# A change to a kernel

A Trainium2 kernel in raw Bass. Each change is traced through the code before it is run; then its result is given, and at the end why.

## The kernel

This version passes the check below. Parts that the changes do not touch are left out, as marked.

~~~python
from contextlib import ExitStack
import numpy as np
import concourse.bass as bass
import concourse.mybir as mybir
F32 = mybir.dt.float32
BF16 = mybir.dt.bfloat16
I32 = mybir.dt.int32
U32 = mybir.dt.uint32
ALU = mybir.AluOpType
ACT = mybir.ActivationFunctionType
AX = mybir.AxisListType.X
P = 128
BATCH, SEQ, D = 16, 256, 128
T = BATCH * SEQ
NT = T // P
QT = SEQ // P
LN_EPS = 1e-5
NEG = -9e15
E0, I0, IS0 = 8, 512, 1024
CAP = 5 * T // 4 // E0
CT = CAP // P
SLOTS = E0 * CAP
HALF = CAP // 2
RMS_EPS = float(np.finfo(np.float32).eps)
GT = 4
NG = NT // GT
BIG = 3e38
NH, HD = 16, 8
SLOPES = [float(np.float32(2.0 ** (-0.5 * (i + 1)))) for i in range(NH)]
MAX_BIAS = 8.0
PARTS = 3
TILE = 32
HG = P // TILE
KROWS = PARTS * PARTS * HD
LIN = KROWS
MROW = LIN + 2 * PARTS
KALL = MROW + PARTS
FULL = 4
CLAMPED = 9
RING = 4
QK_SCALE = float(HD) ** -0.5
E1, I1, GD = 8, 512, 16
TILES = NT + E1
ROW = D + 4
NO_TOKEN = 1 << 20
W_ALL = 2 * I1 + I1 // P + D
EXP_LAG = 25
PRENORM, NORM, TURN, HT, QKV, QK_COPY, VALUES = -37, -34, -30, -29, -26, -25, -19
SPLIT_MAX, TURN_MAX, COPY_MAX = NH + 1, NH + 3, NH + 4
BACK = NH - 1 + EXP_LAG + 5
TURN_0, DIVIDE_0, TURN_1, DIVIDE_1 = BACK, BACK + 1, BACK + 3, BACK + 4
TURN_OUT, COPY_OUT, OUT, RESIDUAL = BACK + 6, BACK + 7, BACK + 9, BACK + 10
FIRST_SLOT, LAST_SLOT = PRENORM, NH * (BATCH - 1) + RESIDUAL + 1
def bf16_parts(value):
    parts, rest = [], np.float32(value)
    for _ in range(PARTS):
        bits = int(np.array(rest, np.float32).view(np.uint32))
        bits = (bits + 0x7FFF + ((bits >> 16) & 1)) & 0xFFFF0000
        part = np.array(bits, np.uint32).view(np.float32)
        parts.append(float(part))
# ... lines 61 to 73 left out
def alive(b, n):
    return not isinstance(b, int) or 0 <= b < n
def pipelined(eng, step, n, lag, peel=2, places=2, ahead=0):
    for b in range(peel):
        step(b, b % places)
    with eng.Fori(peel // places, (n - ahead) // places) as i:
        for k in range(places):
            step(places * i + k, k)
    for b in range(n - ahead, n + lag):
        step(b, b % places)
# ... lines 84 to 87 left out
def _build(nc, t, ctx):
    def sb(name, shape, dt=F32):
        return ctx.enter_context(nc.sbuf_tensor(name, shape, dt))
    def sem(name):
        return ctx.enter_context(nc.semaphore(name))
    bank = [ctx.enter_context(nc.psum_tensor(f"bank{n}", [P, 512], F32)) for n in range(8)]
    x = sb("x", [P, NT, D])
    ident = sb("ident", [P, P])
    stats = sb("stats", [P, NT, 6])
    mean = sb("mean", [P, NT])
    var = sb("var", [P, NT])
    rstd = sb("rstd", [P, NT])
    ln_tmp = sb("ln_tmp", [P, 4, NT])
# ... lines 101 to 109 stand in the diff
    spare_slot = sb("spare_slot", [P, NT, 2])
    ones_t = sb("ones_t", [P, NT])
    rt = [sb(f"rt{k}", [P, NT, E0])[:] for k in range(6)]
    rs = [sb(f"rs{k}", [P, NT])[:] for k in range(8)]
    tile_rs = sb("tile_rs", [P, 3, E1])
    owner = sb("owner", [P, TILES])[:]
    oh = sb("oh", [P, 2, NT, E0])[:]
    picked_b = sb("picked_b", [P, NT, E0], BF16)[:]
    alibi = sb("alibi", [P, NH, SEQ + P])
    w3 = sb("w3", [P, 3 * D])
    w_out = sb("w_out", [P, D])
    bqk = sb("bqk", [P, 2])
    bv = sb("bv", [P, D])
    bo = sb("bo", [P, D])
    w_redT = sb("w_redT", [GD, D])
    wgT = sb("wgT", [GD, E1])
    wg_all = sb("wg_all", [P, E1, GD])
    w_gate = sb("w_gate", [P, E1])
    inv_norm = sb("inv_norm", [P, E1])
    half = sb("half", [P, E1])
    tile_no = sb("tile_no", [P, TILES, E1])
    empty_row = sb("empty_row", [P, ROW])
    send5_slot = sb("send5_slot", [P, 4, 1], U32)
    slot5 = sb("slot5", [P, NT], U32)
# ... lines 134 to 140 stand in the diff
    ARENA = 37190
    arena = sb("arena", [P, ARENA])
    used = [0]
    def carve(shape, dt=F32):
        n = int(np.prod(shape[1:])) * (2 if dt == BF16 else 4) // 4
        a = arena[:, used[0]:used[0] + n]
        used[0] += n
        assert used[0] <= ARENA, used
        if dt != F32:
            a = a.bitcast(dt)
        if len(shape) > 2:
            names = "abcde"[:len(shape) - 1]
            a = a.rearrange(f"p ({' '.join(names)}) -> p {' '.join(names)}",
                            **{n: m for n, m in zip(names[1:], shape[2:])})
        return a
# ... lines 156 to 172 left out
    xf = carve([P, NT, D])
    xfT = carve([P, T])
    h4 = carve([P, 2, GT, D])
    xf_tile = carve([P, 2, GT * P])
    w_router = carve([P, E0])
    w_sg = carve([P, IS0])
    w_su = carve([P, IS0])
    w_sd = carve([P, IS0 // P, D])
    sil = carve([P, 2, GT * P])
# ... lines 182 to 193 stand in the diff
    qs = carve([P, RING, NH, SEQ], BF16)
    ks = carve([P, RING, NH, SEQ], BF16)
    given = carve([P, 2, 2 * QT, D])
    bn3 = carve([P, 2, QT, 6])
    mv = carve([P, 2, QT, 3])
    rstd3 = carve([P, 2, QT])
    h3 = carve([P, 2, QT, D])
    hT3 = carve([P, SEQ])
    qkf = carve([P, 2, SEQ])
# ... lines 203 to 230 left out
    send5 = carve([P, 4, ROW])
    xr = carve([P, 4, ROW])
# ... lines 233 to 254 left out
    s_read = sem("s_read")
    mask_a = sem("mask_a")
    mask_b = sem("mask_b")
    mask_done = sem("mask_done")
    max_done = sem("max_done")
    exp_done = sem("exp_done")
    pT_tr = sem("pT_tr")
    pT_done = sem("pT_done")
    pv_mm = sem("pv_mm")
# ... lines 264 to 270 stand in the diff
    h4_done = sem("h4_done")
    xf_done = sem("xf_done")
    tr4_done = sem("tr4_done")
    xfT_done = sem("xfT_done")
    xft_done = sem("xft_done")
    router_mm = sem("router_mm")
    d12_done = sem("d12_done")
    e2_done = sem("e2_done")
    picked = sem("picked")
# ... lines 280 to 284 left out
    sent = [sem(f"sent{k}") for k in range(4)]
# ... lines 286 to 288 left out
    down_mm = sem("down_mm")
    down_read = sem("down_read")
    ew_in = [sem(f"ew_in{k}") for k in range(2)]
    xg_in = [sem(f"xg_in{k}") for k in range(2)]
    xg_tr = sem("xg_tr")
    xgT_done = sem("xgT_done")
    eo_out = [sem(f"eo_out{k}") for k in range(2)]
    x_dram = t["L0_attn_x"].rearrange("b (u p) d -> p (b u) d", p=P)
    out_dram = t["out"].rearrange("b (u p) d -> p (b u) d", p=P)
# ... lines 298 to 304 stand in the diff
    st_a = sem("st_a")
    st_b = sem("st_b")
    var3_done = sem("var3_done")
    rstd3_done = sem("rstd3_done")
    h3_done = sem("h3_done")
    tr3 = sem("tr3")
    hT3_done = sem("hT3_done")
    qk3_mm = sem("qk3_mm")
    v3_mm = sem("v3_mm")
# ... lines 314 to 361 left out
    sent5 = [sem(f"sent5{k}") for k in range(4)]
    xr_in = [sem(f"xr_in{k}") for k in range(4)]
    hj_done = sem("hj_done")
    own_done = sem("own_done")
    trj = sem("trj")
    hjT_done = sem("hjT_done")
    up_mm = sem("up_mm")
    gelu_done = sem("gelu_done")
    down5_mm = sem("down5_mm")
# ... lines 371 to 378 stand in the diff
    def wait_apart(eng, *waits):
        for s, v in waits:
            eng.wait_ge(s, v)
            eng.sem_inc(waits_met, 1)
    block = ctx.enter_context(nc.Block())
    def psum_T(p):
        return bank[0][:, 256 * p:256 * p + 256]
    def psum_V(p):
        return bank[2][:, 256 * p:256 * p + 256]
    @block.sync
    def _(sp):
# ... lines 390 to 393 left out
        for dst, src in ((w3[:], t["w3"]), (w_out[:], t["w_out"]), (bqk[:], t["bqk"]),
                         (bv[:], t["bv"].partition_broadcast(P)), (bo[:], t["bo"].partition_broadcast(P))):
            sp.dma_start(dst, src).then_inc(w3_in, 16)
        sp.dma_start(w_router, t["L0_ffn_router_w"]).then_inc(w_router_in, 16)
        sp.dma_start(w_sg, t["L0_ffn_sg"]).then_inc(w_shared_in, 16)
        sp.dma_start(w_su, t["L0_ffn_su"]).then_inc(w_shared_in, 16)
        sp.dma_start(w_sd, t["L0_ffn_sd"].rearrange("(c p) d -> p c d", p=P)).then_inc(w_shared_in, 16)
        for dst, src in ((w_redT[:], t["w_redT"]), (wgT[:], t["wgT"]), (wg_all[:], t["wg"].partition_broadcast(P))):
            sp.dma_start(dst, src).then_inc(gate_in, 16)
# ... lines 403 to 414 stand in the diff
            sp.dma_start(w_eg[:, p], t["L0_ffn_rg"][bass.ds(e, 1)].rearrange("a d f -> d (a f)")).then_inc(ew_in[p], 16)
            sp.dma_start(w_eu[:, p], t["L0_ffn_ru"][bass.ds(e, 1)].rearrange("a d f -> d (a f)")).then_inc(ew_in[p], 16)
            sp.dma_start(w_ed[:, p], t["L0_ffn_rd"][bass.ds(e, 1)].rearrange("a (c f) d -> f (a c) d", f=P)).then_inc(ew_in[p], 16)
        def load_expert(e, p):
# ... lines 419 to 436 stand in the diff
            wait_apart(sp, (parts_out[c % 2], 16 * (c // 2 + 1)), *([(st3_mm, NH * (c - RING + 1))] if c >= RING else []))
            rows = part_dram[c % 2].rearrange("w a (d h) t -> w (a d) h t", d=HD)
            for a in range(PARTS):
                r = PARTS * HD * a
# ... lines 441 to 462 stand in the diff
            at = (0, I1, 2 * I1)[n]
            sp.dma_start(w_all[:, :, at:at + width], t[name]).then_inc(w_all_in, 16)
        sp.dma_start(w_all[:, :, 2 * I1 + I1 // P:W_ALL], t["b2"].partition_broadcast(P)).then_inc(w_all_in, 16)
        def sorted_rows(j, p):
            if alive(j - 4, TILES):
                sp.wait_ge(rj_done, j - 3)
            sp.dma_start(xr[:, p], sorted_dram[bass.ds(P * j, P)]).then_inc(xr_in[p], 16)
        for k in range(4):
            sp.wait_ge(sent5[k], 16 * NT // 4)
        pipelined(sp, sorted_rows, TILES, 0, 4, 4)
# ... lines 473 to 475 left out
    def _(pool):
        nc.gpsimd.memset(ident[:], 0.0).then_inc(const_zero, 1)
        nc.gpsimd.memset(keep[:], 1.0).then_inc(const_zero, 1)
        nc.gpsimd.memset(minus_half[:], -0.5).then_inc(const_zero, 1)
        pool.wait_ge(const_zero, 3)
        nc.gpsimd.affine_select(out=ident[:], in_=ident[:], compare_op=ALU.not_equal, fill=1.0, base=0,
                                pattern=[[-1, P]], channel_multiplier=1).then_inc(const_done, 1)
        nc.gpsimd.affine_select(out=keep[:], in_=keep[:], compare_op=ALU.is_ge, fill=0.0, base=0,
                                pattern=[[-P, QT], [1, SEQ]], channel_multiplier=-1).then_inc(const_done, 1)
# ... lines 485 to 491 stand in the diff
        nc.gpsimd.affine_select(out=upper[:], in_=ones_b[:], compare_op=ALU.is_gt, fill=0.0, base=0,
                                pattern=[[1, P]], channel_multiplier=-1)
        nc.gpsimd.iota(iota_e[:], pattern=[[0, NT], [1, E0]], base=0, channel_multiplier=0,
                       allow_small_or_imprecise_dtypes=True)
        nc.gpsimd.iota(spare_slot[:], pattern=[[2 * P, NT], [1, 2]], base=SLOTS, channel_multiplier=2,
                       allow_small_or_imprecise_dtypes=True).then_inc(const_done, 1)
        nc.gpsimd.memset(empty_row[:], 0.0).then_inc(empty_set, 1)
        pool.wait_ge(empty_set, 1)
        nc.gpsimd.memset(empty_row[:, D:D + 1], float(NO_TOKEN)).then_inc(empty_set, 1)
        nc.gpsimd.memset(half[:], 0.5)
        nc.gpsimd.iota(tile_no[:], pattern=[[1, TILES], [0, E1]], base=0, channel_multiplier=0,
                       allow_small_or_imprecise_dtypes=True)
        nc.gpsimd.iota(token_no[:], pattern=[[P, NT]], base=0, channel_multiplier=1,
                       allow_small_or_imprecise_dtypes=True).then_inc(const_done, 1)
        rsqrt(0)
        nc.gpsimd.iota(alibi[:, 0, :], pattern=[[-1, SEQ + P]], base=P, channel_multiplier=1,
                       allow_small_or_imprecise_dtypes=True).then_inc(alibi_done, 1)
# ... lines 509 to 513 left out
                    nc.gpsimd.memset(slope_row[:, NH * a + h:NH * a + h + 1], v)
        nc.gpsimd.tensor_copy(ident_b[:], ident[:]).then_inc(slope_set, 1)
        rsqrt(1)
        pool.wait_ge(ms_done, 1)
        nc.gpsimd.tensor_tensor(r_rms, r_rms, minus_half[:], ALU.pow).then_inc(rms_done, 1)
        def keep_rows(g, p):
            wait_apart(pool, (h4_done, g + 1))
            nc.gpsimd.tensor_copy(xf[:, bass.ds(GT * g, GT), :], h4[:, p]).then_inc(xf_done, 1)
        pipelined(pool, keep_rows, NG, 0)
        def send(i):
# ... lines 524 to 536 stand in the diff
        with pool.Fori(1, NT // 4) as i:
            send(i)
        strip_steps = [0]
        def strip(ins):
            strip_steps[0] += 1
            ins.then_inc(strip_step, 1)
            wait_apart(pool, (strip_step, strip_steps[0]))
        def bias_strips():
            pool.wait_ge(slope_in, 16)
            strip(nc.gpsimd.iota(rel, pattern=[[1, SEQ + P]], base=-P, channel_multiplier=-1, allow_small_or_imprecise_dtypes=True))
            for h in range(CLAMPED):
# ... lines 548 to 552 left out
                else:
                    parts = [strip_b[:, STRIP[h] + a, :] for a in range(n)]
                    f, r, src = bias_f[:, 0:SEQ], bias_r[:, 0:SEQ], rel[:, P:P + SEQ]
                    strip(nc.gpsimd.tensor_scalar(f, src, -SLOPES[h], MAX_BIAS, ALU.mult, ALU.add))
                    strip(nc.gpsimd.tensor_scalar(f, f, 0.0, None, ALU.min))
                strip(nc.gpsimd.tensor_copy(parts[0], f))
                if n == PARTS:
                    strip(nc.gpsimd.tensor_tensor(r, f, parts[0], ALU.subtract))
                    strip(nc.gpsimd.tensor_copy(parts[1], r))
                    strip(nc.gpsimd.tensor_tensor(parts[2], r, parts[1], ALU.subtract))
            n = PARTS * NH
            strip(nc.gpsimd.memset(one_row[0:n], 1.0))
            strip(nc.gpsimd.iota(rel[0:n, 0:SEQ], pattern=[[1, SEQ]], base=0, channel_multiplier=0, allow_small_or_imprecise_dtypes=True))
            strip(nc.gpsimd.tensor_copy(q_row[0:n], rel[0:n, 0:SEQ]))
# ... lines 567 to 581 stand in the diff
        def parts(c):
            wait_apart(pool, (qk3_done, c + 1), *([(parts_out[(c - 1) % 2], 16 * ((c - 1) // 2 + 1))] if c >= 1 else []))
            nc.gpsimd.tensor_copy(part[:, :, 0, :], qkf).then_inc(split, 1)
            wait_apart(pool, (split, 3 * c + 1))
            nc.gpsimd.tensor_tensor(qkf, qkf, part[:, :, 0, :], ALU.subtract).then_inc(split, 1)
            wait_apart(pool, (split, 3 * c + 2))
# ... lines 588 to 604 stand in the diff
        def send_sorted(i):
            for k in range(4):
                if not isinstance(i, int):
                    pool.wait_ge(sent5[k], 16 * i)
                nc.gpsimd.tensor_copy(send5[:, k, 0:D], x[:, 4 * i + k, :])
                nc.gpsimd.tensor_copy(send5[:, k, D:ROW], extra[:, 4 * i + k, :])
                nc.gpsimd.tensor_copy(send5_slot[:, k, :], slot5[:, bass.ds(4 * i + k, 1)]).then_inc(staged5, 1)
            wait_apart(pool, (staged5, 4 * i + 4))
            for k in range(4):
                nc.gpsimd.indirect_dma_start(out=sorted_dram, out_offset=bass.IndirectOffsetOnAxis(ap=send5_slot[:, k, :], axis=0),
                                             in_=send5[:, k, :], in_offset=None).then_inc(sent5[k], 16)
        def store(j, p):
            wait_apart(pool, (rj_done, j + 1))
            nc.gpsimd.indirect_dma_start(out=out_rows, out_offset=bass.IndirectOffsetOnAxis(ap=token[:, p, :], axis=0),
                                         in_=rj[:, p, :], in_offset=None, bounds_check=T - 1,
                                         oob_is_err=False).then_inc(stored[p], 16)
        pool.wait_ge(slots5_done, 1)
        pool.wait_ge(prefill5, 16)
        send_sorted(0)
        with pool.Fori(1, NT // 4) as i:
            send_sorted(i)
        pipelined(pool, store, TILES, 0)
    chain = [0]
# ... lines 628 to 634 stand in the diff
            chain[0] += 1
            ins.then_inc(dve_chain, 1)
            dve.wait_ge(dve_chain, chain[0])
        def norm_stats():
            m0, m1 = stats[:, :, 1], stats[:, :, 4]
            v0, v1 = stats[:, :, 2], stats[:, :, 5]
            link(nc.vector.tensor_tensor(ln_tmp[:, 0, :], m0, m1, ALU.add))
            nc.vector.tensor_scalar(mean[:], ln_tmp[:, 0, :], 0.5, None, ALU.mult)
            link(nc.vector.tensor_tensor(ln_tmp[:, 1, :], m0, m1, ALU.subtract))
            link(nc.vector.tensor_tensor(ln_tmp[:, 2, :], ln_tmp[:, 1, :], ln_tmp[:, 1, :], ALU.mult))
            nc.vector.tensor_tensor(ln_tmp[:, 3, :], v0, v1, ALU.add)
            link(nc.vector.tensor_scalar(ln_tmp[:, 2, :], ln_tmp[:, 2, :], D / 4.0, None, ALU.mult))
            link(nc.vector.tensor_tensor(ln_tmp[:, 3, :], ln_tmp[:, 2, :], ln_tmp[:, 3, :], ALU.add))
            nc.vector.tensor_scalar(var[:], ln_tmp[:, 3, :], 1.0 / D, LN_EPS, ALU.mult,
                                    ALU.add).then_inc(var_done, 1)
# ... lines 650 to 663 left out
        def step(b, p):
            if alive(b, BATCH):
                if not isinstance(b, int) or b >= 2:
                    dve.wait_ge(tr_done, b - 1)
                for u in range(QT):
                    last = nc.vector.tensor_scalar(h[:, p, u, :], x[:, 2 * b + u, :], mean[:, bass.ds(2 * b + u, 1)],
                                                   rstd[:, bass.ds(2 * b + u, 1)], ALU.subtract, ALU.mult)
                last.then_inc(ln_done, 1)
            c, q = b - 3, 1 - p
            if alive(c, BATCH):
# ... lines 674 to 677 left out
                for u in range(QT):
                    nc.vector.scalar_tensor_tensor(out=x[:, 2 * c + u, :], in0=bank[6 + q][:, P * u:P * u + P],
                                                   scalar=rinv[:, q, u:u + 1], in1=x[:, 2 * c + u, :],
                                                   op0=ALU.mult, op1=ALU.add).then_inc(att_done, 1)
# ... lines 682 to 685 left out
            if alive(c, BATCH):
# ... lines 687 to 689 left out
                nc.vector.scalar_tensor_tensor(out=scores[:, q], in0=bank[3 + q][:].rearrange("p (u k) -> p u k", u=QT),
                                               scalar=float(D) ** -0.5, in1=keep[:], op0=ALU.mult,
# ... lines 692 to 696 left out
                for u in range(QT):
                    last = nc.vector.tensor_tensor_reduce(scores[:, q, u, :], scores[:, q, u, :], zeros_masked[:, u, :],
                                                          -1.0, 3e38, ALU.add, ALU.min, negmax[:, q, u:u + 1])
                last.then_inc(mask_done, 1)
        pipelined(dve, step, BATCH, 3, 4)
# ... lines 702 to 708 left out
        nc.vector.tensor_scalar(r_rms, ln_tmp[:, 0, :], RMS_EPS, None, ALU.add).then_inc(ms_done, 1)
        def norm4(g, p):
            if alive(g, NG):
# ... lines 712 to 714 left out
                for j in range(GT):
                    last = nc.vector.tensor_scalar(h4[:, p, j, :], x[:, GT * g + j, :], mean[:, bass.ds(GT * g + j, 1)],
                                                   rstd[:, bass.ds(GT * g + j, 1)], ALU.subtract, ALU.mult)
# ... lines 718 to 725 left out
        pipelined(dve, norm4, NG, 1, 4)
        def first_max(values, n, onehot, index, best):
            eq, cand = rt[4], rt[5]
            link(nc.vector.tensor_reduce(best, values, AX, ALU.max))
            link(nc.vector.tensor_tensor(eq, values, best.unsqueeze(2).to_broadcast([P, NT, E0]), ALU.is_equal))
            link(nc.vector.scalar_tensor_tensor(out=cand, in0=eq, scalar=-float(E0), in1=iota_e[:], op0=ALU.mult, op1=ALU.add))
            link(nc.vector.tensor_reduce(index, cand, AX, ALU.min))
            link(nc.vector.tensor_scalar(index, index, float(E0), None, ALU.add))
            link(nc.vector.tensor_tensor(onehot, iota_e[:], index.unsqueeze(2).to_broadcast([P, NT, E0]), ALU.is_equal))
        def ranks(out, counted):
            totals, upto = rt[4], rt[5]
            dve.wait_ge(counted, 1)
            link(nc.vector.tensor_copy(totals, bank[7][:, 256:512].rearrange("p (t e) -> p t e", e=E0)))
            for e in range(E0):
                last = nc.vector.tensor_tensor_scan(upto[:, :, e], ones_t[:], totals[:, :, e], 0.0, ALU.mult, ALU.add)
            link(last)
            link(nc.vector.tensor_tensor(out, upto, totals, ALU.subtract))
            link(nc.vector.tensor_tensor(out, out, bank[7][:, 0:256].rearrange("p (t e) -> p t e", e=E0), ALU.add))
# ... lines 744 to 747 left out
        link(nc.vector.tensor_tensor(logits, bank[6][:, 0:256].rearrange("p (t e) -> p t e", e=E0),
                                     r_rms.unsqueeze(2).to_broadcast([P, NT, E0]), ALU.mult))
        first_max(logits, 0, oh[:, 0], rs[0], rs[1])
        link(nc.vector.scalar_tensor_tensor(out=rest, in0=oh[:, 0], scalar=-BIG, in1=logits, op0=ALU.mult, op1=ALU.add))
        first_max(rest, 1, oh[:, 1], rs[2], rs[3])
        nc.vector.tensor_tensor(rs[4], rs[3], rs[1], ALU.subtract).then_inc(d12_done, 1)
        nc.vector.tensor_tensor(picked_b, oh[:, 0], oh[:, 1], ALU.add).then_inc(picked, 1)
        dve.wait_ge(e2_done, 1)
        link(nc.vector.tensor_scalar(rs[6], rs[5], 1.0, None, ALU.add))
        link(nc.vector.reciprocal(rs[7], rs[6]))
        weight = rk[0]
        nc.vector.tensor_copy(weight[:, :, 0], rs[7])
        link(nc.vector.tensor_tensor(weight[:, :, 1], rs[5], rs[7], ALU.mult))
        ranks(rank, count_mm)
        mine = rk[1]
# ... lines 763 to 781 stand in the diff
            dve.wait_ge(sil_done, n + 1)
            if free is not None:
                dve.wait_ge(down_mm, free)
            nc.vector.tensor_tensor(out, sil[:, k, 0:out.shape[1]], bank[4 + k][:, 0:out.shape[1]], ALU.mult).then_inc(hid_done, 1)
        def shared(g, p):
            for c in range(8):
                if alive(g, NG):
                    product(8 * g + c, c % 2, hidden[:, p, c, :], g - 1 if alive(g - 2, NG) else None)
                d, q = g - 1, 1 - p
                if c == 4 and alive(d, NG):
                    dve.wait_ge(down_mm, d + 1)
                    xs = x[:, bass.ds(GT * d, GT), :]
                    nc.vector.tensor_tensor(xs, bank[6 + q][:].rearrange("p (j d) -> p j d", d=D), xs, ALU.add).then_inc(down_read, 1)
        pipelined(dve, shared, NG, 1, 4)
        def routed(s, p):
            e, q = s - 1, 1 - p
            for k in range(8):
                if alive(e, E0):
                    c, half = k // 2, k % 2
                    product(8 * NG + 8 * e + k, half, hidden_e(q)[:, c, HALF * half:HALF * half + HALF], NG + e - 1 if alive(e - 2, E0) else NG)
                d = s - 2
                if k == 4 and alive(d, E0):
                    dve.wait_ge(down_mm, NG + d + 1)
                    if alive(d - 2, E0):
                        dve.wait_ge(eo_out[p], eo_count(d, p))
                    nc.vector.tensor_copy(eo[:, p, 0:4, :], bank[6][:].rearrange("p (j d) -> p j d", d=D))
                    nc.vector.tensor_copy(eo[:, p, 4, :], bank[7][:, 0:P]).then_inc(down_read, 1)
        pipelined(dve, routed, E0, 2, 4)
        dve.wait_ge(w3_in, 80)
        link(nc.vector.tensor_scalar(bqk[:, 0:1], bqk[:, 0:1], QK_SCALE, None, ALU.mult))
# ... lines 812 to 818 stand in the diff
                for u in range(QT):
                    last = nc.vector.scalar_tensor_tensor(out=x[:, 2 * c + u, :], in0=given[:, p, 2 * u + k, :],
                                                          scalar=gate_w[:, 2 * c + u, k:k + 1], in1=x[:, 2 * c + u, :],
                                                          op0=ALU.mult, op1=ALU.add)
                    if k == 0:
                        last.then_inc(comb_a, 1)
            last.then_inc(comb_done, 1)
            wait_apart(dve, (comb_done, c + 1), *([(rstd3_done, c - 1)] if c >= 2 else []))
            for u in range(QT):
# ... lines 828 to 834 left out
            nc.vector.tensor_scalar(mv[:, p, :, 2], mv[:, p, :, 1], LN_EPS, None, ALU.add).then_inc(var3_done, 1)
# ... lines 836 to 843 left out
        def values(c):
# ... lines 845 to 847 left out
            for u in range(QT):
                last = nc.vector.tensor_tensor(v3[:, c % RING, u, :, 0:HD], bank[6][:, SEQ + D * u:SEQ + D * u + D].rearrange("p (h d) -> p h d", d=HD),
                                               bv[:].rearrange("p (h d) -> p h d", d=HD), ALU.add)
            last.then_inc(v3_done, 1)
        def row_max(n):
# ... lines 853 to 856 left out
            for u in range(QT):
                last = nc.vector.tensor_tensor_reduce(biased[n % 2 * QT + u], bank[n % 2][:, SEQ * u:SEQ * u + SEQ],
                                                      alibi[:, h, P * (1 - u):P * (1 - u) + SEQ], -1.0, BIG,
                                                      ALU.add, ALU.min, nmax3[:, c % 2, u, h:h + 1])
# ... lines 861 to 871 left out
        def divide(e, u):
# ... lines 873 to 878 left out
            nc.vector.tensor_tensor(o3[:, u].rearrange("p (h d) -> p h d", d=HD), sums[:, :, 0:HD],
                                    rinv3[:, u].unsqueeze(2).to_broadcast([P, NH, HD]), ALU.mult).then_inc(o3_done, 1)
        def residual(e):
            dve.wait_ge(out3_mm, e + 1)
            xs = x[:, QT * e:QT * e + QT, :]
            nc.vector.tensor_tensor(xs, bank[5][:, 0:SEQ].rearrange("p (u d) -> p u d", d=D), xs, ALU.add).then_inc(res3_a, 1)
            dve.wait_ge(res3_a, 2 * e + 1)
            nc.vector.tensor_tensor(xs, xs, bo[:].unsqueeze(1).to_broadcast([P, QT, D]), ALU.add).then_inc(res3_a, 1)
# ... lines 887 to 912 left out
        nc.vector.tensor_reduce(inv_norm[:], wg_all[:], AX, ALU.add).then_inc(sq_done, 1)
# ... lines 914 to 919 left out
        def norm5(g, p):
            if alive(g, NG):
                if alive(g - 2, NG):
                    dve.wait_ge(tr5, g - 1)
                for j in range(GT):
                    last = nc.vector.tensor_scalar(h5[:, p, j, :], x[:, GT * g + j, :], mean[:, bass.ds(GT * g + j, 1)],
                                                   rstd[:, bass.ds(GT * g + j, 1)], ALU.subtract, ALU.mult)
# ... lines 927 to 933 left out
        pipelined(dve, norm5, NG, 1, 4)
        dve.wait_ge(router5_mm, NG)
        logits, less, rank = rt[0], rt[1], rt[2]
        link(nc.vector.tensor_tensor(logits, bank[6][:, 0:256].rearrange("p (t e) -> p t e", e=E1),
                                     inv_norm[:].unsqueeze(1).to_broadcast([P, NT, E1]), ALU.mult))
        first_max(logits, 0, oh[:, 0], rs[0], rs[1])
        nc.vector.tensor_copy(picked_b, oh[:, 0]).then_inc(picked5, 1)
        nc.vector.tensor_tensor(less, logits, rs[1].unsqueeze(2).to_broadcast([P, NT, E1]), ALU.subtract).then_inc(less_done, 1)
        ranks(rank, count5_mm)
        counts, first, upto = tile_rs[:, 0], tile_rs[:, 1], tile_rs[:, 2]
        link(nc.vector.tensor_scalar(counts, rt[5][:, NT - 1, :], float(P - 1), None, ALU.add))
# ... lines 945 to 947 left out
        link(nc.vector.tensor_tensor_scan(upto, ones_t[:, 0:E1], counts, 0.0, ALU.mult, ALU.add))
        link(nc.vector.tensor_tensor(first, upto, counts, ALU.subtract))
        link(nc.vector.tensor_scalar(upto, first, float(P), None, ALU.mult))
        link(nc.vector.tensor_tensor(rank, rank, upto.unsqueeze(1).to_broadcast([P, NT, E1]), ALU.add))
        link(nc.vector.tensor_tensor(rank, rank, oh[:, 0], ALU.mult))
        link(nc.vector.tensor_reduce(rs[2], rank, AX, ALU.add))
        nc.vector.tensor_copy(slot5[:], rs[2])
        tiles = tile_no[:]
        link(nc.vector.tensor_tensor(tiles, tiles, first.unsqueeze(1).to_broadcast([P, TILES, E1]), ALU.is_ge))
        link(nc.vector.tensor_reduce(owner, tiles, AX, ALU.add))
        nc.vector.tensor_scalar(tile_expert[:], owner, -1.0, None, ALU.add)
        dve.wait_ge(exp5_done, 1)
        link(nc.vector.tensor_reduce(rs[3], less, AX, ALU.add))
# ... lines 961 to 966 left out
        def tile_step(j, p):
            if alive(j, TILES):
                if alive(j - 4, TILES):
                    dve.wait_ge(y_done, j - 3)
                e = dve.value_load(tile_expert[0:1, bass.ds(j, 1)], min_val=0, max_val=E1 - 1)
                nc.vector.tensor_copy(w_own[:, p], w_all[:, bass.ds(e, 1), :].rearrange("p a w -> p (a w)")).then_inc(own_done, 1)
# ... lines 973 to 978 left out
            if alive(c, TILES):
                dve.wait_ge(down5_mm, c + 1)
                nc.vector.tensor_tensor(yj[:, q2], bank[4 + q2][:, 0:D], w_own[:, q, 2 * I1 + I1 // P:W_ALL], ALU.add).then_inc(y_done, 1)
# ... lines 982 to 985 left out
                nc.vector.scalar_tensor_tensor(out=rj[:, q2], in0=yj[:, q2], scalar=xr[:, q, D + 1:D + 2],
                                               in1=xr[:, q, 0:D], op0=ALU.mult, op1=ALU.add).then_inc(rj_done, 1)
        pipelined(dve, tile_step, TILES, 3, 8, 4)
    @block.scalar
    def _(act):
# ... lines 991 to 1020 left out
        pipelined(act, step, BATCH, 2, 4)
        def keep_xT(g, p):
            act.wait_ge(xft_done, g + 1)
            nc.scalar.activation(xfT[:, bass.ds(GT * P * g, GT * P)], xf_tile[:, p], ACT.Copy).then_inc(xfT_done, 1)
        pipelined(act, keep_xT, NG, 0)
# ... lines 1026 to 1035 left out
        pipelined(act, shared, NG, 0)
        def routed(s, p):
            if alive(s, E0):
                act.wait_ge(xg_tr, s + 1)
                if alive(s - 2, E0):
                    act.wait_ge(gu_mm, 8 * NG + 8 * (s - 1))
                nc.scalar.activation(xgT[:, p, 0:512], bank[0][:], ACT.Copy)
                nc.scalar.activation(xgT[:, p, 512:CAP], bank[1][:, 0:P], ACT.Copy).then_inc(xgT_done, 1)
            e = s - 1
            if alive(e, E0):
                for k in range(8):
                    silu(8 * NG + 8 * e + k, k % 2, HALF)
        pipelined(act, routed, E0, 1, 4)
# ... lines 1049 to 1112 left out
        pipelined(act, tile_step, TILES, 1, 4, 4)
    @block.tensor
    def _(pe):
        pe.wait_ge(const_done, 2)
        pe.wait_ge(w_in, 16)
        def step(b, p):
            if alive(b, BATCH):
# ... lines 1120 to 1122 left out
                for u in range(QT):
                    last = nc.tensor.transpose(psum_T(p)[:, P * u:P * u + P], h[:, p, u, :], ident[:])
# ... lines 1125 to 1135 left out
            if alive(c, BATCH):
# ... lines 1137 to 1139 left out
                for k in range(QT):
                    for u in range(QT):
                        last = nc.tensor.transpose(bank[5][:, SEQ * k + P * u:SEQ * k + P * u + P],
                                                   probs[:, p, u, P * k:P * k + P], ident[:])
# ... lines 1144 to 1169 left out
        pipelined(pe, step, BATCH, 2, 4)
        pe.wait_ge(w_router_in, 16)
        def route(g, p):
            if alive(g, NG):
# ... lines 1174 to 1176 left out
                for j in range(GT):
                    last = nc.tensor.transpose(bank[p][:, P * j:P * j + P], h4[:, p, j, :], ident[:])
                last.then_inc(tr4_done, 1)
            c, q = g - 1, 1 - p
            if alive(c, NG):
                pe.wait_ge(xft_done, c + 1)
                for j in range(GT):
                    last = nc.tensor.matmul(bank[6][:, bass.ds(E0 * (GT * c + j), E0)], xf_tile[:, q, P * j:P * j + P],
                                            w_router, start=True, stop=True)
                last.then_inc(router_mm, 1)
        pipelined(pe, route, NG, 1, 4)
# ... lines 1188 to 1197 left out
        def shared(g, p):
            for c in range(8):
                if alive(g, NG):
                    if c == 0:
                        pe.wait_ge(xfT_done, g + 1)
                    gate_up(8 * g + c, c % 2, 512, w_sg[:, P * c:P * c + P], w_su[:, P * c:P * c + P],
                            xfT[:, bass.ds(512 * g, 512)])
# ... lines 1205 to 1208 left out
                if c == 1 and alive(d, NG):
                    pe.wait_ge(hid_done, 8 * (d + 1))
                    if alive(d - 2, NG):
                        pe.wait_ge(down_read, d - 1)
                    elif d == 1:
                        pe.wait_ge(slots_done, 1)
                    for j in range(GT):
                        for f in range(8):
                            last = nc.tensor.matmul(bank[6 + q][:, D * j:D * j + D], hidden[:, q, f, P * j:P * j + P],
                                                    w_sd[:, f, :], start=(f == 0), stop=(f == 7))
                    last.then_inc(down_mm, 1)
        pipelined(pe, shared, NG, 1, 4)
        def routed(s, p):
            if alive(s, E0):
                pe.wait_ge(xg_in[p], 8 * (s - p) + 16)
# ... lines 1224 to 1230 stand in the diff
                if alive(e, E0):
                    c, half = k // 2, k % 2
                    if k == 0:
                        pe.wait_ge(xgT_done, e + 1)
                        pe.wait_ge(ew_in[q], 24 * (e - q) + 48)
                    gate_up(8 * NG + 8 * e + k, half, HALF, w_eg[:, q, P * c:P * c + P], w_eu[:, q, P * c:P * c + P],
                            xgT[:, q, HALF * half:HALF * half + HALF])
                d = s - 2
                if k == 1 and alive(d, E0):
                    pe.wait_ge(hid_done, 8 * NG + 8 * (d + 1))
                    pe.wait_ge(down_read, NG + d)
                    for j in range(CT):
# ... lines 1243 to 1247 left out
        pipelined(pe, routed, E0, 2, 4)
        pe.wait_ge(w3_in, 80)
        def turn(c):
# ... lines 1251 to 1253 left out
            for u in range(QT):
                last = nc.tensor.transpose(bank[6][:, P * u:P * u + P], h3[:, c % 2, u, :], ident[:])
# ... lines 1256 to 1320 left out
        def turn_back(e, u):
# ... lines 1322 to 1326 left out
            for g in range(NH // HG):
                last = nc.tensor.transpose(bank[5][:, P * g:P * g + P], oTu[:, g, P * u:P * u + P], ident[:])
            last.then_inc(ob_tr, 1)
        def turn_out(e):
            pe.wait_ge(o3_done, QT * (e + 1))
            for u in range(QT):
                last = nc.tensor.transpose(bank[5][:, P * u:P * u + P], o3[:, u, :], ident[:])
# ... lines 1334 to 1366 left out
        def route5(g, p):
            if alive(g, NG):
# ... lines 1369 to 1371 left out
                for j in range(GT):
                    last = nc.tensor.transpose(bank[p][:, P * j:P * j + P], h5[:, p, j, :], ident[:])
                last.then_inc(tr5, 1)
            c, q = g - 1, 1 - p
            if alive(c, NG):
# ... lines 1377 to 1379 left out
                for j in range(GT):
                    last = nc.tensor.matmul(bank[6][:, bass.ds(E1 * (GT * c + j), E1)], h5T[:, q, P * j:P * j + P],
                                            w_gate[:], start=True, stop=True)
                last.then_inc(router5_mm, 1)
        pipelined(pe, route5, NG, 1, 4)
        pe.wait_ge(picked5, 1)
        count(count5_mm)
        def tile_step(j, p):
            if alive(j, TILES):
# ... lines 1389 to 1391 left out
                nc.tensor.transpose(bank[p % 2][:, 0:P], hj[:, p % 2], ident[:]).then_inc(trj, 1)
# ... lines 1393 to 1411 left out
        pipelined(pe, tile_step, TILES, 2, 4, 4)
# ... lines 1413 to 1415 left out
def layout(inputs):
    a = {n: np.asarray(inputs[n]) for n in _INS}
    a["L0_ffn_router_w"] = a["L0_ffn_router_w"].T
# ... lines 1419 to 1423 left out
    a["w_redT"] = a.pop("L1_ffn_w_red").T
    a["wg"] = a.pop("L1_ffn_wg")
    a["wgT"] = a["wg"].T
    w, b = a.pop("L1_attn_in_proj_weight"), a.pop("L1_attn_in_proj_bias")
    by_d = [i.reshape(NH, HD, *i.shape[1:]).swapaxes(0, 1).reshape(i.shape) for i in (w[:D], w[D:2 * D], b[:D], b[D:2 * D])]
    a["w3"] = np.concatenate([by_d[0], by_d[1], w[2 * D:]]).T
    a["bqk"] = np.stack(by_d[2:], axis=1)
    a["bv"] = b[2 * D:]
    a["w_out"] = a.pop("L1_attn_out_proj_weight").T
# ... lines 1433 to 1435 left out
def kernel(**inputs):
# ... lines 1437 to 1440 left out
    t = {n: nc.dram_tensor(f"in_{n}", a.shape, mybir.dt.from_np(a.dtype), kind="ExternalInput").ap()
         for n, a in arrays.items()}
    t["out"] = nc.dram_tensor("out_x", OUT_SHAPE, F32, kind="ExternalOutput").ap()
# ... lines 1444 to 1446 left out
~~~

## The check

Each version is built for the chip and then run in the instruction-level simulator with its race detector on. The run must end, and the outputs must be finite and agree with the reference within bounds. A version can fail by a data race, a semaphore race, a deadlock, NaN or inf, wrong values, a read of memory that it has not written, or a refusal by the build. The simulator fills memory that was never written with NaN and refuses most reads of bytes that still belong to an earlier tile.

## Change 1, to the kernel above

~~~diff
--- before.py
+++ after.py
@@ -101,9 +101,7 @@
     token_no = sb("token_no", [P, NT])
     minus_half = sb("minus_half", [P, NT])
     slot = sb("slot", [P, NT, 2], U32)
-    slot_back = sb("slot_back", [P, NT, 2], U32)
     gate_w = sb("gate_w", [P, NT, 2])
-    zeros = sb("zeros", [P, P])
     upper = sb("upper", [P, P], BF16)
     ones_b = sb("ones_b", [P, P], BF16)
     iota_e = sb("iota_e", [P, NT, E0])
@@ -134,7 +132,7 @@
     n_int = sb("n_int", [P, E1], I32)
     tile_expert = sb("tile_expert", [P, TILES], I32)
     token = sb("token", [P, 2, 1], U32)
-    give_slot = sb("give_slot", [P, 2, 2 * QT], U32)
+    back_row = sb("back_row", [P, 2, CT, 1], U32)
     ident_b = sb("ident_b", [P, P], BF16)
     slope_row = sb("slope_row", [1, PARTS * NH])
     slope_col = sb("slope_col", [PARTS * NH, 1])
@@ -182,12 +180,12 @@
     w_eg = carve([P, 2, I0])
     w_eu = carve([P, 2, I0])
     w_ed = carve([P, 2, I0 // P, D])
-    xg = carve([P, 2, CT, D])
+    xg = carve([P, 2, CT, ROW])
     xgT = carve([P, 2, CAP])
     eo = carve([P, 2, CT, D])
     r_rms = carve([P, NT])
-    rk = [carve([P, NT, 2]) for _ in range(5)]
-    send_rows = carve([P, 4, D])
+    rk = [carve([P, NT, 2]) for _ in range(4)]
+    send_rows = carve([P, 4, 2, ROW])
     send_slot = sb("send_slot", [P, 4, 2], U32)
     after_routed = used[0]
     used[0] = 0
@@ -264,7 +262,6 @@
     rinv_done = sem("rinv_done")
     att_done = sem("att_done")
     out_done = sem("out_done")
-    zeros_set = sem("zeros_set")
     prefill = sem("prefill")
     ms_done = sem("ms_done")
     rms_done = sem("rms_done")
@@ -298,7 +295,7 @@
     w3_in = sem("w3_in")
     waits_met = sem("waits_met")
     alibi_done = sem("alibi_done")
-    give_staged = sem("give_staged")
+    back_rows_done = sem("back_rows_done")
     given_in = [sem(f"given_in{k}") for k in range(2)]
     comb_a = sem("comb_a")
     comb_done = sem("comb_done")
@@ -371,8 +368,8 @@
     y_done = sem("y_done")
     rj_done = sem("rj_done")
     stored = [sem(f"stored{k}") for k in range(2)]
-    xg_dram = nc.dram_tensor("xg_rows", (SLOTS + 2 * T, D), F32).ap()
-    eo_dram = nc.dram_tensor("eo_rows", (SLOTS + 1, D), F32).ap()
+    xg_dram = nc.dram_tensor("xg_rows", (SLOTS + 2 * T, ROW), F32).ap()
+    back_dram = nc.dram_tensor("back_rows", (2 * T, D), F32).ap()
     sorted_dram = nc.dram_tensor("sorted_rows", (TILES * P, ROW), F32).ap()
     out_rows = t["out"].rearrange("b s d -> (b s) d")
     part_dram = nc.dram_tensor("qk_parts", (2, 2, PARTS, P, SEQ), BF16).ap()
@@ -403,12 +400,12 @@
         sp.wait_ge(empty_set, 2)
         sp.dma_start(sorted_dram.rearrange("(p n) d -> p n d", p=P),
                      empty_row[:].unsqueeze(1).to_broadcast([P, TILES, ROW])).then_inc(prefill5, 16)
+        sp.dma_start(xg_dram[0:SLOTS].rearrange("(p n) d -> p n d", p=P),
+                     empty_row[:].unsqueeze(1).to_broadcast([P, SLOTS // P, ROW])).then_inc(prefill, 16)
+        sp.dma_start(back_dram.rearrange("(p n) d -> p n d", p=P),
+                     empty_row[:, 0:D].unsqueeze(1).to_broadcast([P, 2 * T // P, D])).then_inc(prefill, 16)
         sp.wait_ge(slope_set, 2)
         sp.dma_start(slope_col[:], slope_row[:]).then_inc(slope_in, 16)
-        sp.wait_ge(zeros_set, 1)
-        sp.dma_start(xg_dram[0:SLOTS].rearrange("(p n) d -> p n d", p=P),
-                     zeros[:].unsqueeze(1).to_broadcast([P, SLOTS // P, D])).then_inc(prefill, 16)
-        sp.dma_start(eo_dram[SLOTS:SLOTS + 1], zeros[0:1, :]).then_inc(prefill, 16)
         def load_weights(e, p):
             if alive(e - 2, E0):
                 sp.wait_ge(down_mm, NG + e - 1)
@@ -419,18 +416,15 @@
             if alive(e, E0):
                 if alive(e - 2, E0):
                     sp.wait_ge(xg_tr, e - 1)
+                    sp.wait_ge(back_rows_done, e - 1)
                 sp.dma_start(xg[:, p], xg_dram[bass.ds(CAP * e, CAP)].rearrange("(j p) d -> p j d", p=P)).then_inc(xg_in[p], 16)
                 if not isinstance(e, int) or e >= 2:
                     load_weights(e, p)
-            c, q = e - 3, 1 - p
-            if alive(c, E0):
-                sp.wait_ge(down_read, NG + c + 1)
-                sp.dma_start(eo_dram[bass.ds(CAP * c, CAP)].rearrange("(j p) d -> p j d", p=P), eo[:, q]).then_inc(eo_out[q], 16)
         load_weights(0, 0)
         load_weights(1, 1)
         for k in range(4):
             sp.wait_ge(sent[k], 32 * NT // 4)
-        pipelined(sp, load_expert, E0, 3, 4)
+        pipelined(sp, load_expert, E0, 0, 4)
         def replicate(c):
             wait_apart(sp, (parts_done, c + 1), *([(qk3_in[(c - 2) % RING], 192 * ((c - 2) // RING + 1))] if c >= 2 else []))
             sp.dma_start(part_dram[c % 2].rearrange("w a p t -> p (w a) t"), part.rearrange("p w a t -> p (w a) t")).then_inc(parts_out[c % 2], 16)
@@ -441,22 +435,33 @@
                 sp.dma_start(ks[r:r + PARTS * HD, c % RING], rows[1]).then_inc(qk3_in[c % RING], 16)
                 for k in range(PARTS):
                     sp.dma_start(qs[r + HD * k:r + HD * k + HD, c % RING], rows[0, HD * a:HD * a + HD]).then_inc(qk3_in[c % RING], 16)
+        def load_given(c):
+            if c >= 2:
+                wait_apart(sp, (comb_done, c - 1))
+            sp.dma_start(given[:, c % 2].rearrange("p (u k) d -> p u (k d)", u=QT),
+                         back_dram[2 * SEQ * c:2 * SEQ * (c + 1)].rearrange("(u p k) d -> p u (k d)", u=QT, p=P)).then_inc(given_in[c % 2], 16)
         def send_max(c):
             wait_apart(sp, (max_rows_done, c + 1))
             sp.dma_start(qs[MROW:KALL, c % RING], max_rows[0:PARTS * NH, c % 2]).then_inc(max_in[c % 2], 16)
         for k in range(2):
-            sp.wait_ge(eo_out[k], 16 * E0 // 2)
+            sp.wait_ge(eo_out[k], 16 * CT * E0 // 2)
+        load_given(0)
+        load_given(1)
         sp.wait_ge(rows_set, 1)
         for r in range(RING):
             for dst, first, src in ((qs, LIN, q_row), (qs, LIN + PARTS, slope_rows), (ks, LIN, slope_rows),
                                     (ks, LIN + PARTS, k_row), (ks, MROW, one_row)):
                 sp.dma_start(dst[first:first + PARTS, r], src[0:PARTS * NH]).then_inc(rows_in, 16)
+        load_given(2)
         replicate(0)
+        load_given(3)
         sp.wait_ge(rows_in, 16 * 5 * RING)
         replicate(1)
         for c in range(BATCH):
             if alive(c + 2, BATCH):
                 replicate(c + 2)
+            if alive(c + 4, BATCH):
+                load_given(c + 4)
             send_max(c)
         sp.wait_ge(st3_mm, NH * BATCH)
         for n, (name, width) in enumerate((("w1", I1), ("w2", I1), ("b1", I1 // P))):
@@ -485,7 +490,6 @@
         def rsqrt(n):
             pool.wait_ge(var_done, n + 1)
             nc.gpsimd.tensor_tensor(rstd[:], var[:], minus_half[:], ALU.pow).then_inc(rstd_done, 1)
-        nc.gpsimd.memset(zeros[:], 0.0).then_inc(zeros_set, 1)
         nc.gpsimd.memset(ones_b[:], 1.0).then_inc(const_zero, 1)
         nc.gpsimd.memset(ones_t[:], 1.0)
         pool.wait_ge(const_zero, 4)
@@ -524,13 +528,14 @@
             for k in range(4):
                 if not isinstance(i, int):
                     pool.wait_ge(sent[k], 32 * i)
-                nc.gpsimd.tensor_copy(send_rows[:, k, :], xf[:, 4 * i + k, :])
+                nc.gpsimd.tensor_copy(send_rows[:, k, :, 0:D], xf[:, bass.ds(4 * i + k, 1), :].to_broadcast([P, 2, D]))
+                nc.gpsimd.tensor_scalar(send_rows[:, k, :, D], spare_slot[:, 4 * i + k, :], -float(SLOTS), None, ALU.add)
                 nc.gpsimd.tensor_copy(send_slot[:, k, :], slot[:, 4 * i + k, :]).then_inc(staged, 1)
             wait_apart(pool, (staged, 4 * i + 4))
             for k in range(4):
                 for j in range(2):
                     nc.gpsimd.indirect_dma_start(out=xg_dram, out_offset=bass.IndirectOffsetOnAxis(ap=send_slot[:, k, j:j + 1], axis=0),
-                                                 in_=send_rows[:, k, :], in_offset=None).then_inc(sent[k], 16)
+                                                 in_=send_rows[:, k, j, :], in_offset=None).then_inc(sent[k], 16)
         pool.wait_ge(slots_done, 1)
         pool.wait_ge(prefill, 32)
         send(0)
@@ -567,15 +572,19 @@
             strip(nc.gpsimd.tensor_scalar(k_row[0:n], rel[0:n, 0:SEQ], -1.0, None, ALU.mult))
             nc.gpsimd.tensor_scalar(slope_rows[0:n], one_row[0:n], slope_col[:, 0:1], None, ALU.mult).then_inc(rows_set, 1)
         bias_strips()
-        def give(c):
-            if c >= 2:
-                wait_apart(pool, (comb_done, c - 1))
-            for u in range(QT):
-                nc.gpsimd.tensor_copy(give_slot[:, c % 2, 2 * u:2 * u + 2], slot_back[:, 2 * c + u, :]).then_inc(give_staged, 1)
-            wait_apart(pool, (give_staged, 2 * c + 2))
-            for j in range(2 * QT):
-                nc.gpsimd.indirect_dma_start(out=given[:, c % 2, j, :], out_offset=None, in_=eo_dram,
-                                             in_offset=bass.IndirectOffsetOnAxis(ap=give_slot[:, c % 2, j:j + 1], axis=0)).then_inc(given_in[c % 2], 16)
+        def give_back(e):
+            p, before = e % 2, e // 2
+            pool.wait_ge(xg_in[p], 16 * (before + 1))
+            if before:
+                pool.wait_ge(eo_out[p], 16 * CT * before)
+            nc.gpsimd.tensor_copy(back_row[:, p, :, 0], xg[:, p, :, D]).then_inc(back_rows_done, 1)
+            wait_apart(pool, (back_rows_done, e + 1), (down_read, NG + e + 1))
+            for j in range(CT):
+                nc.gpsimd.indirect_dma_start(out=back_dram, out_offset=bass.IndirectOffsetOnAxis(ap=back_row[:, p, j, :], axis=0),
+                                             in_=eo[:, p, j, :], in_offset=None, bounds_check=2 * T - 1,
+                                             oob_is_err=False).then_inc(eo_out[p], 16)
+        for e in range(E0):
+            give_back(e)
         def root(c):
             pool.wait_ge(var3_done, c + 1)
             nc.gpsimd.tensor_tensor(rstd3[:, c % 2], mv[:, c % 2, :, 2], minus_half[:, 0:QT], ALU.pow).then_inc(rstd3_done, 1)
@@ -588,17 +597,11 @@
             nc.gpsimd.tensor_copy(part[:, :, 1, :], qkf).then_inc(split, 1)
             wait_apart(pool, (split, 3 * c + 3))
             nc.gpsimd.tensor_tensor(part[:, :, 2, :], qkf, part[:, :, 1, :], ALU.subtract).then_inc(parts_done, 1)
-        for k in range(2):
-            pool.wait_ge(eo_out[k], 16 * E0 // 2)
-        give(0)
         root(0)
-        give(1)
         for c in range(BATCH):
             parts(c)
             if alive(c + 1, BATCH):
                 root(c + 1)
-            if alive(c + 2, BATCH):
-                give(c + 2)
         rsqrt(2)
         pool.wait_ge(sq_done, 1)
         nc.gpsimd.tensor_tensor(inv_norm[:], inv_norm[:], half[:], ALU.pow).then_inc(norm_root, 1)
@@ -628,7 +631,7 @@
     def hidden_e(p):
         return hidden[:, p].rearrange("p c t -> p (c t)")[:, 0:I0 // P * CAP].rearrange("p (c t) -> p c t", t=CAP)
     def eo_count(e, p):
-        return 8 * (e - p)
+        return 8 * CT * (e - p)
     @block.vector
     def _(dve):
         def link(ins):
@@ -763,19 +766,15 @@
         for k in range(2):
             link(nc.vector.tensor_tensor(rt[3], oh[:, k], rank, ALU.mult))
             link(nc.vector.tensor_reduce(mine[:, :, k], rt[3], AX, ALU.add))
-        fits, goes, back = rk[2], rk[3], rk[4]
+        fits, goes = rk[2], rk[3]
         link(nc.vector.tensor_scalar(fits, mine, float(CAP), None, ALU.is_lt))
         for k in range(2):
             last = nc.vector.scalar_tensor_tensor(out=goes[:, :, k], in0=rs[2 * k], scalar=float(CAP), in1=mine[:, :, k],
                                                   op0=ALU.mult, op1=ALU.add)
         link(last)
-        link(nc.vector.tensor_scalar(back, goes, -float(SLOTS), None, ALU.add))
-        link(nc.vector.tensor_tensor(back, back, fits, ALU.mult))
-        link(nc.vector.tensor_scalar(back, back, float(SLOTS), None, ALU.add))
         link(nc.vector.tensor_tensor(goes, goes, spare_slot[:], ALU.subtract))
         link(nc.vector.tensor_tensor(goes, goes, fits, ALU.mult))
         link(nc.vector.tensor_tensor(goes, goes, spare_slot[:], ALU.add))
-        nc.vector.tensor_copy(slot_back[:], back)
         nc.vector.tensor_tensor(gate_w[:], weight, fits, ALU.mult)
         nc.vector.tensor_copy(slot[:], goes).then_inc(slots_done, 1)
         def product(n, k, out, free):
@@ -812,7 +811,7 @@
         link(nc.vector.memset(v3.rearrange("p b u h d -> p (b u h d)"), 1.0))
         def prenorm(c):
             p = c % 2
-            dve.wait_ge(given_in[p], 64 * (c // 2 + 1))
+            dve.wait_ge(given_in[p], 16 * (c // 2 + 1))
             for k in range(2):
                 if k == 1:
                     dve.wait_ge(comb_a, 2 * c + 2)
@@ -1224,7 +1223,7 @@
                 if alive(s - 1, E0):
                     pe.wait_ge(xgT_done, s)
                 for j in range(CT):
-                    last = nc.tensor.transpose(bank[j // 4][:, P * (j % 4):P * (j % 4) + P], xg[:, p, j, :], ident[:])
+                    last = nc.tensor.transpose(bank[j // 4][:, P * (j % 4):P * (j % 4) + P], xg[:, p, j, 0:D], ident[:])
                 last.then_inc(xg_tr, 1)
             e, q = s - 1, 1 - p
             for k in range(8):
~~~

### Trace

1. Hunks in order.
- `slot_back`, `zeros` go; `give_slot` becomes `back_row` [P,2,CT,1] U32.
- `xg` rows grow from D=128 to ROW=132; `rk` drops to 4; `send_rows` becomes [P,4,2,ROW].
- `zeros_set` goes; `give_staged` becomes `back_rows_done`.
- `xg_dram` rows grow to ROW; `eo_dram` becomes `back_dram` (2T, D).
- SP: both prefills source `empty_row`; `load_expert` gains a `back_rows_done` wait and loses the `eo` store; new `load_given`; `eo_out` target 16·CT·E0/2.
- Pool: `send` stages two rows with an index in column D; `give` becomes `give_back`, a scatter of `eo`; the pool's `eo_out` waits go.
- DVE: `eo_count` times CT; `back` arithmetic goes; `given_in` 64 becomes 16.
- PE: the transpose reads `xg[:, p, j, 0:D]`.

2. Numbers. T=4096, NT=32, CAP=640, CT=5, SLOTS=5120, ROW=132, NG=8, E0=8.

3. Arena space. `xg` grows 2·5·4=40 words. `rk` shrinks 64. `send_rows` goes from 512 to 1056, +544. Net +520 words, 2080 bytes per partition. The carves of this phase are partly left out (lines 156 to 172, `hidden` among them), so the total against `ARENA = 37190` cannot be formed. The printed carves add up to xf 4096, xfT 4096, h4 1024, xf_tile 1024, w_router 8, w_sg/su/sd 3072, sil 1024, w_eg/eu/ed 3072, xg 1320, xgT 1280, eo 1280, r_rms 32, rk 256, send_rows 1056: 22640 words. `hidden` is indexed [P,2,8,512], 8192 words if fp32, giving 30832. That is well under 37190 as far as the printed lines go. Outside the arena, SBUF shrinks.

4. Who writes each byte of `send_rows` before the scatter reads it? The scatter reads `in_=send_rows[:, k, j, :]`, all 132 columns.
- `tensor_copy(send_rows[:, k, :, 0:D], ...)` writes columns 0 to 127.
- `tensor_scalar(send_rows[:, k, :, D], spare_slot..., -float(SLOTS), ...)` writes column 128.
- Columns 129, 130 and 131 have no writer in `send`. No memset of `send_rows` stands in the diff.
The sibling `send_sorted` fills the whole tail with `tensor_copy(send5[:, k, D:ROW], extra[...])`; the new `send` does not.

5. Could those bytes have been written under an earlier carve? `carve` hands out views of one tensor `arena`, and `used[0] = 0` resets between phases. The first attention phase (`h`, `scores`, `probs` and others) is carved in lines 156 to 172, which are left out. `send_rows` is the last carve of its phase, at a printed offset of at least 21584 words. The printed uses of the first phase suggest small tiles: `h` 512 words, `scores` 1024, `probs` 1024. No printed first-phase write reaches an offset above 21584. The later-phase carves `qs`, `ks` and `w_all` are written only after the routed part. So on the printed lines, words 129 to 131 of each of the 8 staged rows are unwritten at `send(0)`. The first indirect DMA, k=0, j=0, reads them on every schedule.

6. Where do those words go? They land in `xg_dram` columns 129 to 131, then in `xg[:, p, j, 129:132]`. PE reads `0:D` only and `give_back` reads column D only. NaN fill would never reach an output. The fault is therefore the read itself, a DMA reading SBUF bytes never written, which the check lists as a failure. The care taken elsewhere to prefill `xg_dram` and `sorted_dram` in full fits that rule.

7. Index arithmetic. `spare_slot` = SLOTS + 2P·t + j + 2p, from `pattern=[[2 * P, NT], [1, 2]]` with multiplier 2. Minus SLOTS gives 256t+2p+j, at most 8191 = 2T−1, exact in fp32. `load_given(c)` reads rows 512c onward as "(u p k)": row 512c+256u+2p+k, which matches t=2c+u. The destination index is 2u+k, as in `given[:, p, 2 * u + k, :]`. Empty slots carry NO_TOKEN from `empty_row[:, D]`, above `bounds_check=2 * T - 1`, and are skipped. Dropped tokens keep the zero prefill, since `empty_row[:, 0:D]` is zero. The mapping holds.

8. `prefill`. Two DMAs of 16 follow `sp.wait_ge(empty_set, 2)`; the pool waits `prefill, 32`, the full sum. That wait precedes `give_back`, so the scatter follows the prefill of `back_dram`.

9. Staging order in `send`. The `staged` increment sits on the third copy. The three instructions each work on a core's own partitions, and the Trainium skill, GPSIMD Engine Reference, says a core starts the next instruction after finishing its share of the previous one. Reuse at trip i waits `sent[k], 32 * i`, two DMAs per trip. Final 32·8=256 matches SP.

10. `give_back` counts.
- e=0: `xg_in[0]`≥16, copy, `back_rows_done`=1, wait `down_read`≥9, five scatters, `eo_out[0]`=80.
- e=2: `xg_in[0]`≥32, `eo_out[0]`≥80.
- e=7: `xg_in[1]`≥64, `eo_out[1]`≥240, `down_read`≥16.
Can a later load fill `xg_in[p]` early? The load for e+2 waits `back_rows_done, e+1`, which follows the pool's wait, so it cannot. The same wait keeps `xg[:, p]` from overwrite during the index copy. DVE at d=2, p=0 waits 8·5·2=80; at d=7, p=1 waits 40·6=240. Both are the full counts of earlier scatters. Totals are 4·80=320 = 16·5·8/2.

11. Deadlock? SP load 2 needs `give_back(0)`'s copy, which needs only load 0. Load 3 needs `give_back(1)`'s copy, which needs `down_read`≥9, DVE at s=2, k=4. That needs PE's down matmul at s=2, k=1, and PE's s=2 needs `xg_in[0]`≥32, load 2, which is available. One step on: load 4 needs `give_back(2)`'s copy, after `down_read`≥10, DVE s=3, PE s=3, load 3. Each load e from 3 on depends on PE step e−1, so no cycle forms. SP's `load_weights(e)` waits `down_mm` NG+e−1, PE step e at k=1, which needs `ew_in` of expert e−1 only, issued earlier. The pool reaches `give_back` after `bias_strips`, which needs `slope_in`, issued before these loads.

12. Removed waits. The pool loses its `eo_out` waits before `root(0)`. `root(0)` waits `var3_done`, behind `given_in[0]`, behind SP's `eo_out`≥320 waits, so the order survives. `load_given(0)` writes arena bytes after the same waits as the old `give(0)`. `load_given(c)` waits `comb_done, c - 1`, one DMA per slot in flight, 16·(c//2+1). `load_given(3)` needs `prenorm(1)`, and `load_given(c+4)` follows `replicate(c+2)`, which implies `prenorm(c+2)` done. The slot schedule of DVE is left out.

13. Weighing. Semaphore counts, indices and the expert pipeline close. The open items are the arena total, which looks roomy, and columns 129 to 131 of `send_rows`. The latter is read by the first scatter of `send(0)` on every schedule, before any other new code but the prefills. It would pass only if unprinted earlier writes cover those words or a DMA read of them is tolerated. The forecast is a read of unwritten memory.

Verdict before the run: it reads memory that it has not written, or goes out of bounds (chance of passing: 22 in 100).

### Result

The version read memory that it had not written, or went out of bounds.

~~~text
RuntimeError: Attempt to read data for sbuf tensor arena (id: 63) accessed memory that's partially uninitialized
~~~

## Trying a fix

Step 4 of the trace found it. The message names `arena` as partially uninitialized, which fits `in_=send_rows[:, k, j, :]`: 132 columns read, 0 to 128 written, 129 to 131 not. The message does not print the columns. A repair must write these three columns of all eight staged rows before `send(0)`.

~~~diff
--- before.py
+++ after.py
@@ -539,4 +539,5 @@
         pool.wait_ge(slots_done, 1)
         pool.wait_ge(prefill, 32)
+        nc.gpsimd.memset(send_rows.rearrange("p k j d -> p (k j) d")[:, :, D + 1:ROW], 0.0)
         send(0)
         with pool.Fori(1, NT // 4) as i:
~~~

The memset fills columns 129 to 131 of all eight staged rows. It follows `slots_done`, like the other writes of `send_rows`, and precedes every `staged` increment on the same engine, so the scatter's wait covers it. No column is written twice before the scatter, and no count or size changes. The remaining risks are the left-out arena carves, a refused access pattern and a later fault in `give_back` or `load_given`; their traced counts close, so a pass is likely. Chance of passing: 77 in 100.

The patched version passed the check.

The pass confirms that the unwritten bytes lay in columns 129 to 131 of `send_rows`, and that no later fault in `give_back` or `load_given` shows; the patched version was not run on a chip. The one memset before `send(0)` serves every trip, since nothing in `send` overwrites these columns. By the printed code the memset changes no value that is used: it ends the refused read and so only quiets the check. It gives up no part of the change. The sentence before the patch that a repair "must" write the columns before `send(0)` is too strict: by the rule they may also be written inside `send` before the scatter, or staged rows of D + 1 columns may be sent to DRAM rows of that width.

## Why change 1 failed

The message gives the rule: a DMA's read of SBUF fails when part of its range is uninitialized. By the printed code the values in that part are never used, so the rule does not depend on their use. Before the change `send_rows` was D wide, and one copy filled it.

By the printed code, only the checker objects to the unwritten columns: the stale words travel by DMA alone, and no compute instruction reads them (not run on a chip).

The trace in hindsight. Step 4 decided it, by listing the writers of each column. The sums of step 3 (22640, 30832) and the counts of step 10 hold on recount.

Three phrases are false. Step 9 puts the `staged` increment on the "third copy": it sits on the third instruction, which is the second `tensor_copy`, after a `tensor_scalar`. Step 13 has "before any other new code but the prefills": the new staging instructions of `send(0)` run before that scatter. Step 6 has `xg_dram` prefilled "in full": the prefill covers `xg_dram[0:SLOTS]`, not the 2T spare rows.

Steps 3 and 5 rested on left-out carves and on shapes inferred from indexing. The results settle three doubts: the arena fits, no earlier write covers all those words, and the simulator refuses the partly uninitialized read. The trace named no second fault, and the patched version showed none.

To carry over. When a change widens a staging row that a DMA moves whole, list the writer of every column up to the new width. The simulator refuses a DMA's read of SBUF that covers unwritten padding even when nothing consumes it.
